# A change to a kernel

A Trainium2 kernel in raw Bass. Each change is traced through the code before it is run; then its result is given, and at the end why.

## The inputs

From the reference program:

~~~python
kernel_name = 'mk_decoder_preln_d2_seqx_r4_ca5b38'
~~~

The reference program's inputs, by name, type and shape:

~~~text
x: float32 [8, 112, 512]
ctx_2048: float32 [8, 375, 512]
mask_Bx1xSxS_fk0: float32 [8, 1, 112, 112]
mask_BxS2_bk0: bool [8, 375]
L0_attn_Wq: float32 [512, 32, 64]
L0_attn_bq: float32 [32, 64]
L0_attn_Wk: float32 [512, 8, 64]
L0_attn_bk: float32 [8, 64]
L0_attn_Wv: float32 [512, 8, 64]
L0_attn_bv: float32 [8, 64]
L0_attn_Wo: float32 [32, 64, 512]
L0_attn_bo: float32 [512]
L0_attn_sinks: float32 [32]
L0_xattn_Wq: float32 [512, 512]
L0_xattn_Wk: float32 [512, 512]
L0_xattn_Wv: float32 [512, 512]
L0_xattn_Wo: float32 [512, 512]
L0_xattn_gate: float32 [1, 32, 1, 1]
L0_ffn_router_logits: float32 [512, 8]
L0_ffn_gating_einsum: float32 [8, 2, 512, 512]
L0_ffn_linear: float32 [8, 512, 512]
L0_ffn_per_expert_scale: float32 [8]
L0_ffn_router_scale: float32 [512]
L1_attn_Wq: float32 [2048, 512]
L1_attn_Wk_down: float32 [64, 512]
L1_attn_Wk_up: float32 [512, 64]
L1_attn_Wv_down: float32 [96, 512]
L1_attn_Wv_up: float32 [512, 96]
L1_attn_k_anchor: float32 [512]
L1_attn_v_anchor: float32 [512]
L1_attn_Wo: float32 [512, 2048]
L1_ffn_amp_w: float32 [512, 512]
L1_ffn_amp_b: float32 [512]
L1_ffn_ph_w: float32 [512, 512]
L1_ffn_ph_b: float32 [512]
L1_ffn_ent_w: float32 [2, 512, 2048]
L1_ffn_ent_b: float32 [2, 2048]
L1_ffn_ent_pw: float32 [2, 2048, 512]
L1_ffn_ent_pb: float32 [2, 512]
L1_ffn_path_w: float32 [2, 2, 512, 512]
L1_ffn_path_b: float32 [2, 2, 512]
L1_ffn_phase: float32 [2, 2, 512]
L1_ffn_ln3_g: float32 [2, 512]
L1_ffn_ln3_b: float32 [2, 512]
L1_ffn_ln4_g: float32 [2, 512]
L1_ffn_ln4_b: float32 [2, 512]
~~~

## The kernel

This version passes the check below. Parts that the changes do not touch are left out, as marked.

~~~python
from contextlib import ExitStack
import numpy as np
import concourse.bass as bass
from concourse import mybir
F32 = mybir.dt.float32
U8 = mybir.dt.uint8
ALU = mybir.AluOpType
ACT = mybir.ActivationFunctionType
AX = mybir.AxisListType
NBATCH = 8
S = 112
D = 512
SC = 375
KC = 125
UB = 2
NU = NBATCH // UB
UT = UB * S
# ... lines 18 to 32 left out
    def activation(self, o, i, f, **k):
        return self.of(size(i))
    def memset(self, o, v):
        return self.of(size(o))
    def tensor_copy(self, o, i):
        return self.of(size(o))
    def tensor_reduce(self, o, i, *_, **k):
        return self.of(size(i))
    def tensor_scalar(self, o, i, *_, **k):
        return self.of(size(i))
    def tensor_tensor(self, o, i, j, *_, **k):
        return self.of(size(o))
    def scalar_tensor_tensor(self, o, i, s, j, *_, **k):
        return self.of(size(o))
    def reciprocal(self, o, i):
        return self.of(size(i))
    def bn_stats(self, o, i):
        return self.of(size(i))
    def bn_aggr(self, o, i):
        return self.of(size(i))
# ... lines 53 to 59 left out
        self.queue, self.issue, self.after = queue, issue, after
# ... lines 61 to 63 left out
class Queue:
    def __init__(self, name, sem):
        self.name, self.sem, self.ops = name, sem, []
# ... lines 67 to 74 left out
class Load:
    def __init__(self, queue, sem, issues, after, mb=0.0):
# ... lines 77 to 101 left out
def count(queues):
# ... lines 103 to 106 left out
    for q in queues:
        n = 0
        for op in q.ops:
            if op.sem is q.sem and op.used:
                n += 1
                op.value = n
def play(engine, queue):
    seen = {}
    for op in queue.ops:
# ... lines 116 to 125 left out
        if op.sem is not queue.sem:
# ... lines 127 to 133 left out
        at = sum(p.shape[1] for p in parts)
# ... lines 135 to 156 left out
    c1, s1 = np.cos(ang), np.sin(ang)
# ... lines 158 to 175 left out
NCST = CONSTS.shape[1]
COLS = {"bq": (0, 16), "bk": (16, 4), "rscale": (20, 4), "kanch": (24, 4), "wr": (28, 32), "entb": (60, 32)}
NCOL = 92
ROWS = {"bv": (0, 512), "bo": (512, 512), "sinks": (1024, 32), "gate": (1056, 32), "pes": (1088, 8),
# ... lines 180 to 183 left out
WSLOTS = 10
LEAD = 8000
# ... lines 186 to 190 left out
def program(nc, a, out, stop=9):
    with ExitStack() as ctx:
        def sb(name, shape, dt=F32):
            return ctx.enter_context(nc.sbuf_tensor(name, shape, dt))
        def sem(name):
            return ctx.enter_context(nc.semaphore(name))
        PS = ctx.enter_context(nc.psum_tensor("PS", [128, 8, 512], F32))
        x = sb("x", [128, NBATCH, D])
        xT = sb("xT", [128, 4, NBATCH * S])
        W = sb("W", [128, WSLOTS, 2048])
        R = sb("R", [128, RSIZE])
        cst = sb("cst", [128, NCST])
        col = sb("col", [128, NCOL])
        row = sb("row", [128, NROW])
        st = sb("st", [128, NBATCH, 6])
        mv = sb("mv", [128, NBATCH, 2])
# ... lines 207 to 212 stand in the diff
        act = Queue("act", sem("s_act"))
# ... lines 214 to 216 left out
        def load(name, pairs, *after, q=sp):
            return Load(q, sem("d_" + name), [
                (lambda e, d=d, s=s: e.dma_start(d, s)) for d, s in pairs], after,
                sum(d.shape[0] * size(d) * 4e-6 for d, s in pairs))
        def last():
            return [q.ops[-1] for q in (pe, dve, act, pool) if q.ops]
        def C(name, lo=0, hi=128):
            at, n = CST[name]
            return cst[lo:hi, at:at + n]
        def CL(name):
            at, n = COLS[name]
            return col[:, at:at + n]
        def RW(name, hi=S):
# ... lines 230 to 232 left out
        def mm(o, l, r, start, stop_, *after):
            work[0] += 4 * size(o)
            return pe(lambda e: e.matmul(o, l, r, start=start, stop=stop_), *after)
# ... lines 236 to 238 left out
        free = [None] * 8
        def pick(banks):
            return min(banks, key=lambda n: when(free[n]))
        LOADS[0] = 0.0
# ... lines 243 to 248 stand in the diff
        read_x = [None] * NBATCH
        ncount = [0]
        def norm(b, deps, src=None, dst=None):
            src = x[0:S, b, :] if src is None else src
            k = ncount[0] % 2
            ncount[0] += 1
            dst_, w = (xn[0:S, k, :], xn_free[k]) if dst is None else (dst, None)
            o1 = dve(lambda e: e.bn_stats(st[0:S, b, :], src), deps)
            o2 = dve(lambda e: e.bn_aggr(mv[0:S, b, :], st[0:S, b, :]), o1)
            o3 = dve(lambda e: e.tensor_scalar(veps[0:S, b:b + 1], mv[0:S, b, 1:2], 1e-5, None, ALU.add), o2)
            o4 = pool(lambda e: e.tensor_tensor(rstd[0:S, b:b + 1], veps[0:S, b:b + 1], mhalf[0:S, 0:1],
                                                ALU.pow), o3, c_mh)
# ... lines 261 to 282 stand in the diff
        xT_free = [None] * NBATCH
        x_ready = [l_x[b // UB] for b in range(NBATCH)]
        def wload(name, slot, src, n, *after):
            return load(name, [(W[:, slot:slot + n, :], src)], *after)
# ... lines 287 to 293 left out
        at = [0]
        def carve(n):
            o = at[0]
            at[0] += n
            assert at[0] <= RSIZE, at[0]
            return R[:, o:o + n]
# ... lines 300 to 303 left out
        SS = carve(2 * 1792).rearrange("p (z n) -> p z n", z=2)
# ... lines 305 to 309 left out
        any0 = [4, 5, 6, 7]
# ... lines 311 to 316 left out
        def rope(bank, ba, bb, cos, sin, da, db, w_out, mmop):
            T4 = t4_buf[0]
            A = PS[:, bank, 0:UT].rearrange("p (b n) -> p b n", b=UB)
# ... lines 320 to 491 left out
        def weave(main, fill, share, lead=LEAD, anyb=(4, 5, 6, 7)):
# ... lines 493 to 517 left out
        def chain(*gens):
            for g in gens:
                yield from g
        def prep(u, banks, extra=None):
            got = []
            for i in range(UB):
                b = u * UB + i
                o5, k, v = norm(b, [x_ready[b]])
                read_x[b] = o5
                if extra:
                    extra(b)
                got.append((b, v, o5, k))
            for b, v, o5, k in got:
                yield [o5]
                put_t(b, v, [o5], pick(banks), k)
            yield [xT_ready[b]]
# ... lines 534 to 536 left out
        for _ in chain(prep(0, any0, add_bo), prep(1, any0, add_bo), project0(0, list(range(8)))):
            pass
        for u in range(NU):
            fill = []
            if u + 2 < NU:
# ... lines 542 to 547 stand in the diff
            last_q0 = [done for done in xT_free]
            l_xw = [wload(f"wx{n}", n, a["wx"][:, n:n + 1, :], 1, last_q0) for n in range(4)]
# ... lines 550 to 560 left out
            SX = carve(2 * 896).rearrange("p (z n) -> p z n", z=2)
# ... lines 562 to 572 left out
            t128 = sb("t128", [128, 128])
            Wx = [W[:, n, :].rearrange("p (k n) -> p k n", k=4) for n in range(4)]
# ... lines 575 to 581 stand in the diff
            qx_free = [None, None]
# ... lines 583 to 677 left out
            def attendx(b):
# ... lines 679 to 691 left out
                def scores(n):
# ... lines 693 to 717 left out
                    else:
# ... lines 719 to 735 left out
                        if par == 1:
# ... lines 737 to 745 stand in the diff
                        got = []
                        for half in range(2):
                            bank = pick(anyx)
                            slot = px_n[0] % 8
                            px_n[0] += 1
                            for h in range(4):
                                e_ = half * 4 + h
                                t = tr(PS[0:S, bank, h * S:(h + 1) * S], SX[0:S, zz, e_ * S:(e_ + 1) * S], S,
                                       o5, free[bank])
                            oe = evac(half, PX[0:S, slot, :], PS[0:S, bank, 0:448], t, px_free[slot])
# ... lines 756 to 770 stand in the diff
                    got = []
                    for t_ in range(3):
                        bank = pick(anyx)
                        slot = px_n[0] % 8
# ... lines 775 to 780 left out
                        free[bank] = oe
# ... lines 782 to 788 stand in the diff
                            oe, slot = got[t_]
# ... lines 790 to 812 left out
                    d6 = dve(lambda e: e.tensor_tensor(OX[0:S, c * 128:(c + 1) * 128],
                                                       OX[0:S, c * 128:(c + 1) * 128], t128[0:S, :], ALU.add),
                             d5, d3)
# ... lines 816 to 829 stand in the diff
                    t = tr(PS[:, bank, c * S:(c + 1) * S], OX[0:S, c * 128:(c + 1) * 128], S, state["o"], free[bank])
# ... lines 831 to 841 left out
                free[bk2] = xa
# ... lines 843 to 850 stand in the diff
                    fills.append(context(b + 1))
# ... lines 852 to 861 stand in the diff
            rt = sb("rt", [128, 12, 64])
# ... lines 863 to 881 stand in the diff
                ssq.append(o)
# ... lines 883 to 930 left out
            cw = dve(lambda e: e.tensor_tensor(r8(11), r8(7), RW("pes").unsqueeze(1).to_broadcast([S, 8, 8]),
                                               ALU.mult), d)
# ... lines 933 to 938 stand in the diff
            for e_ in range(8):
                Wg = W[:, 3 * (e_ % 2):3 * (e_ % 2) + 2, :].rearrange("p a (k n) -> p (a k) n", k=2)
                Wl = W[:, 3 * (e_ % 2) + 2, :].rearrange("p (k n) -> p k n", k=4)
                for h in range(2):
# ... lines 943 to 945 left out
                    for c in range(4):
# ... lines 947 to 957 left out
                        o2 = dve(lambda e, bu=bu, zs=zs, z=z, c=c: e.tensor_tensor(
                            GA[:, z, c, :], GS[:, zs, :], PS[:, bu, 0:448], ALU.mult), o1, o, ga_free[z], f_dve)
# ... lines 960 to 965 stand in the diff
                        for k in range(4):
# ... lines 967 to 969 left out
                        oa = dve(lambda e, bank=bank, b=b, sc=sc: e.scalar_tensor_tensor(
                            x[0:S, b, :], PS[0:S, bank, :], sc, x[0:S, b, :], ALU.mult, ALU.add), o, cw, accd[b])
# ... lines 972 to 982 stand in the diff
            LQ = carve(2 * 16 * UT).rearrange("p (z c a n) -> p z c a n", z=2, c=8, a=2)
# ... lines 984 to 988 left out
            LS = carve(2 * 896).rearrange("p (z n) -> p z n", z=2)
# ... lines 990 to 1008 stand in the diff
            lt_free = [None]
            def projectl(u):
# ... lines 1011 to 1042 left out
                yield
                for c in range(8):
# ... lines 1045 to 1051 stand in the diff
                    yield
                l_done[u] = (kr, vr, qr)
# ... lines 1054 to 1059 stand in the diff
            def attendl(u):
                z = u % 2
                kr, vr, qr = l_done[u]
                todo = [(i, g) for i in range(UB) for g in range(2)]
                state = {}
                def scores(n):
# ... lines 1066 to 1068 left out
                    for j in range(4):
                        for ab in range(2):
                            for r in range(2):
                                ro = slice(64 * r, 64 * r + 64)
                                o = mm(PS[0:S, 2 * zz + r, j * S:(j + 1) * S], LQ[ro, z, 4 * g + j, ab, tk],
# ... lines 1074 to 1080 stand in the diff
                        PS[0:S, 2 * zz:2 * zz + 2, 0:448].rearrange("p r (j n) -> p r j n", j=4),
                        C("causal", 0, S).unsqueeze(1).unsqueeze(1).to_broadcast([S, 2, 4, S]), ALU.add),
                        o, lss_free[zz], f_dve)
# ... lines 1084 to 1102 stand in the diff
                        bank = pick(anyl)
                        slot = lp_n[0] % 4
                        lp_n[0] += 1
                        for j in range(4):
                            h = 4 * r + j
                            t = tr(PS[0:S, bank, j * S:(j + 1) * S], LS[0:S, zz, h * S:(h + 1) * S], S, o4, free[bank])
# ... lines 1109 to 1114 stand in the diff
                        yield oe
# ... lines 1116 to 1121 left out
                        d3 = dve(lambda e, r=r, bank=bank: e.tensor_tensor(
                            LO[0:S, r * 512:(r + 1) * 512].rearrange("p (h n) -> p h n", h=4),
                            PS[0:S, bank, :].rearrange("p (h n) -> p h n", h=4),
                            sm[:, 2, 4 * r:4 * r + 4].unsqueeze(2).to_broadcast([S, 4, 128]), ALU.mult),
# ... lines 1126 to 1132 stand in the diff
                        yield dd[half]
# ... lines 1134 to 1142 left out
                    lo_free[0] = t
# ... lines 1144 to 1150 stand in the diff
                             o, x_ready[b])
# ... lines 1152 to 1184 stand in the diff
            l_c5 = [None] * 8
# ... lines 1186 to 1214 stand in the diff
                    bank = pick(any5)
# ... lines 1216 to 1219 left out
                    sv = S5[0:S, z, :]
# ... lines 1221 to 1227 stand in the diff
                                                   accum_out=s5[0:S, b, 2:3]), o)
# ... lines 1229 to 1257 left out
                for b in range(NBATCH + 1):
                    if b < NBATCH:
# ... lines 1260 to 1270 stand in the diff
                            yield l_ent[l, j]
                        for m in range(4):
                            o = mm(PS[:, m, :], wT[:, m * 128:(m + 1) * 128], pw, k == 0, k == 15, l_ent[l, j],
# ... lines 1274 to 1280 stand in the diff
                        elif kk == 3:
# ... lines 1282 to 1289 left out
                    free[4] = oe
# ... lines 1291 to 1304 stand in the diff
            else:
                weave(readout(), products(), SHARE5)
        if stop >= 6:
# ... lines 1308 to 1310 left out
            H = carve(NBATCH * D).rearrange("p (b n) -> p b n", b=NBATCH)
# ... lines 1312 to 1343 stand in the diff
                        o = mm(PS[0:S, bank, :], xT[:, k, b * S:(b + 1) * S], w[:, k, :], k == 0, k == 3,
                               xT_ready[b], l_ap, free[bank])
# ... lines 1346 to 1380 stand in the diff
                p1 = W[:, 5 + l, :].rearrange("p (k n) -> p k n", k=4)
                m0 = rb(f"ph{l}0", 128).unsqueeze(1).to_broadcast([128, 4, D])
                m1_ = rb(f"ph{l}1", 128).unsqueeze(1).to_broadcast([128, 4, D])
                d0 = dve(lambda e: e.tensor_tensor(p0, p0, m0, ALU.mult), mod, l_pw[l])
                q0 = dve(lambda e: e.tensor_tensor(p1, p1, m1_, ALU.mult), mod, l_pw[l])
                wp = dve(lambda e: e.tensor_tensor(p0, p0, p1, ALU.add), d0, q0)
                d0 = pool(lambda e: e.tensor_tensor(rb(f"pb{l}0"), rb(f"pb{l}0"), rb(f"ph{l}0"), ALU.mult), mod, l_rb)
# ... lines 1388 to 1401 stand in the diff
                r1 = pool(lambda e: e.tensor_tensor(y, hb, rb(bias), ALU.add), hr[b], y_free[z], wd)
                bank = b % 4
                for k in range(4):
                    o = mm(PS[0:S, bank, :], xT[:, k, b * S:(b + 1) * S], w[:, k, :], k == 0, k == 3,
                           xT_ready[b], wd, free[bank])
                xT_free[b] = o
                r2 = dve(lambda e: e.tensor_tensor(y, PS[0:S, bank, :], y, ALU.add), o, r1)
                free[bank] = r2
                o1 = dve(lambda e: e.bn_stats(st[0:S, b, :], y), r2)
                o2 = dve(lambda e: e.bn_aggr(mv[0:S, b, :], st[0:S, b, :]), o1)
                o3 = dve(lambda e: e.tensor_scalar(veps[0:S, b:b + 1], mv[0:S, b, 1:2], 1e-5, None, ALU.add), o2)
                o4 = pool(lambda e: e.tensor_tensor(rstd[0:S, b:b + 1], veps[0:S, b:b + 1], mhalf[0:S, 0:1],
                                                    ALU.pow), o3, c_mh)
                return l, part, b, z, o4
            def finish(l, part, b, z, o4):
                hb = H[0:S, b, :]
                y = TS[0:S, z, :]
                gn, bn = (f"g3{l}", f"b3{l}") if part == 0 else (f"g4{l}", f"b4{l}")
                o5 = dve(lambda e: e.tensor_scalar(y, y, mv[0:S, b, 0:1], rstd[0:S, b:b + 1], ALU.subtract,
                                                   ALU.mult), o4)
                r3 = dve(lambda e: e.tensor_tensor(y, y, rb(gn), ALU.mult), o5, l_rb)
                r4 = pool(lambda e: e.tensor_tensor(hb, y, rb(bn), ALU.add), r3, xT_ready[b])
                y_free[z] = r4
                hr[b] = r4
# ... lines 1426 to 1443 stand in the diff
        count(queues)
        block = ctx.enter_context(nc.Block())
        @block.sync
        def _(e):
            play(e, sp)
            for s_ in stores:
                e.wait_ge(s_.sem, s_.value)
# ... lines 1451 to 1481 left out
    ln = i["L0_ffn_linear"].reshape(8, 4, 128, 512).transpose(0, 2, 1, 3)
# ... lines 1483 to 1528 left out
~~~

## The check

Each version is built for the chip and then run in the instruction-level simulator with its race detector on. The run must end, and the outputs must be finite and agree with the reference within bounds. A version can fail by a data race, a semaphore race, a deadlock, NaN or inf, wrong values, a read of memory that it has not written, or a refusal by the build. The simulator fills memory that was never written with NaN and refuses most reads of bytes that still belong to an earlier tile.

## Change 1, to the kernel above

~~~diff
--- before.py
+++ after.py
@@ -207,6 +207,7 @@
         rstd = sb("rstd", [128, NBATCH])
         veps = sb("veps", [128, NBATCH])
         mhalf = sb("mhalf", [128, 16])
+        pad = sb("pad", [128, 4])
         xn = sb("xn", [128, 2, D])
         pe = Queue("pe", sem("s_pe"))
         dve = Queue("dve", sem("s_dve"))
@@ -243,6 +244,7 @@
         l_c = load("cst", [(cst[:, :], a["consts"]), (col[:, :], a["cols"]), (row[:, :], a["rows"])])
         l_x = [load(f"x{u}", [(x[0:S, u * UB:(u + 1) * UB, :], a["x"][:, u * UB:(u + 1) * UB, :])])
                for u in range(NU)]
+        c_pad = pool(lambda e: e.memset(pad[:, :], 0.0))
         c_mh = pool(lambda e: e.memset(mhalf[:, :], -0.5))
         xn_free = [None, None]
         xT_ready = [None] * NBATCH
@@ -261,22 +263,25 @@
             o5 = dve(lambda e: e.tensor_scalar(dst_, src, mv[0:S, b, 0:1], rstd[0:S, b:b + 1],
                                                ALU.subtract, ALU.mult), o4, w)
             return o5, k, dst_
-        def norm_t(b, deps, bank, src=None):
-            o5, k, v = norm(b, deps, src)
-            read_x[b] = o5
-            return put_t(b, v, [o5], bank, k)
-        def put_t(b, v, deps, bank, k=None, eng=None):
+        def stats(b, deps):
+            o1 = dve(lambda e: e.bn_stats(st[0:S, b, :], x[0:S, b, :]), deps)
+            o2 = dve(lambda e: e.bn_aggr(mv[0:S, b, :], st[0:S, b, :]), o1)
+            return dve(lambda e: e.tensor_scalar(veps[0:S, b:b + 1], mv[0:S, b, 1:2], 1e-5, None, ALU.add), o2)
+        def scaled(b, deps):
+            k = ncount[0] % 2
+            ncount[0] += 1
+            v = xn[0:S, k, :]
+            o5 = dve(lambda e: e.tensor_scalar(v, x[0:S, b, :], mv[0:S, b, 0:1], rstd[0:S, b:b + 1],
+                                               ALU.subtract, ALU.mult), deps, xn_free[k])
+            return o5, k, v
+        def put_t(b, v, deps, bank, k=None):
             for c in range(4):
                 t = tr(PS[:, bank, c * S:(c + 1) * S], v[:, c * 128:(c + 1) * 128], S, deps, free[bank], l_c)
             if k is not None:
                 xn_free[k] = t
-            e_ = act if eng is None else eng
             src_ = PS[:, bank, 0:4 * S].rearrange("p (c n) -> p c n", c=4)
             dst_ = xT[:, :, b * S:(b + 1) * S]
-            if e_ is act:
-                o = act(lambda e: e.activation(dst_, src_, ACT.Copy), t, xT_free[b])
-            else:
-                o = dve(lambda e: e.tensor_copy(dst_, src_), t, xT_free[b])
+            o = act(lambda e: e.activation(dst_, src_, ACT.Copy), t, xT_free[b])
             free[bank] = o
             xT_ready[b] = o
             return o
@@ -542,6 +547,8 @@
                 fill.append(prep(u + 2, any0, add_bo))
             if u + 1 < NU:
                 fill.append(project0(u + 1, any0))
+            elif stop >= 2:
+                fill.append(prep(0, any0))
             weave(attend0(u), chain(*fill), SHARE0)
         if stop >= 2:
             fence = last()
@@ -575,7 +582,7 @@
             l_mk = load("mask", [(MK[0:S], a["mask"])], fence)
             o_tg = act(lambda e: e.activation(tg[:, :], RW("gate", 128), ACT.Tanh), fence)
             ones_x = pool(lambda e: e.memset(VX[0:S, :, :, :, 16:17], 1.0), fence)
-            f_dve = dve(lambda e: e.tensor_copy(veps[0:1, 0:1], veps[0:1, 0:1]), fence)
+            f_dve = dve(lambda e: e.tensor_copy(pad[0:1, 0:1], pad[0:1, 2:3]), fence, c_pad)
             l_ct = [None] * NBATCH
             ct_free = [None, None]
             kc_free = [None, None]
@@ -737,9 +744,8 @@
                             qm_free[c % 2] = o
                             masks(c + 2)
                         state[n] = ops
-                def values(n):
+                def turned(n):
                     c, kind = tasks[n]
-                    pvb = 6 + c % 2
                     if kind == 0:
                         zz = c % 2
                         o5 = state[n]
@@ -756,15 +762,7 @@
                             free[bank] = oe
                             got.append((oe, slot))
                         sx_free[zz] = t
-                        for half in range(2):
-                            oe, slot = got[half]
-                            yield oe
-                            for h in range(4):
-                                ln = 4 * half + h
-                                o = mm(PS[0:S, pvb, ln * 17:ln * 17 + 17], PX[0:S, slot, h * S:(h + 1) * S],
-                                       VX[0:S, z, i, 8 * c + ln, :], True, True, oe, ones_x, free[pvb])
-                            px_free[slot] = o
-                        return
+                        return got
                     par = kind - 1
                     zz = (c * 2 + par) % 2
                     ops = state[n]
@@ -782,7 +780,24 @@
                         got.append((oe, slot))
                         yield
                     p_free[zz] = t
-                    yield oe
+                    return got
+                def values(n):
+                    c, kind = tasks[n]
+                    pvb = 6 + c % 2
+                    got = turn[n]
+                    if kind == 0:
+                        for half in range(2):
+                            oe, slot = got[half]
+                            yield oe
+                            for h in range(4):
+                                ln = 4 * half + h
+                                o = mm(PS[0:S, pvb, ln * 17:ln * 17 + 17], PX[0:S, slot, h * S:(h + 1) * S],
+                                       VX[0:S, z, i, 8 * c + ln, :], True, True, oe, ones_x, free[pvb])
+                            px_free[slot] = o
+                        return
+                    par = kind - 1
+                    ops = state[n]
+                    yield got[2][0]
                     for r in range(4):
                         ln = 2 * r + par
                         for t_ in range(3):
@@ -816,14 +831,17 @@
                     state["o"] = d6
                 masks(0)
                 masks(1)
-                for n in range(len(tasks) + 1):
+                turn = {}
+                for n in range(len(tasks) + 2):
                     if n < len(tasks):
                         if tasks[n][1] == 0:
                             yield qm_done[tasks[n][0] % 2]
                         yield from scores(n)
-                    if n >= 1:
+                    if 1 <= n <= len(tasks):
                         yield state[n - 1]
-                        yield from values(n - 1)
+                        turn[n - 1] = yield from turned(n - 1)
+                    if n >= 2:
+                        yield from values(n - 2)
                 yield state["o"]
                 bank = pick(anyx)
                 for c in range(4):
@@ -843,8 +861,8 @@
                 x_ready[b] = xa
                 kc_free[zc] = px_free[(px_n[0] - 1) % 8]
                 qx_free[z] = px_free[(px_n[0] - 1) % 8]
-            for _ in chain(prep(0, anyx), projectx(0), context(0)):
-                pass
+            weave(projectx(0), context(0), 1.5)
+            moe_stats = []
             for b in range(NBATCH):
                 fills = []
                 if b + 1 < NBATCH:
@@ -852,10 +870,12 @@
                 if b % UB == 0 and b // UB + 1 < NU:
                     fills += [prep(b // UB + 1, anyx), projectx(b // UB + 1)]
                 weave(attendx(b), chain(*fills), SHAREX if len(fills) > 1 else 0.5 * SHAREX)
+                if b == NBATCH - 2:
+                    l_e0 = wload("we0", 0, a["we"][0], 3, pe.ops[-1])
+                moe_stats.append(stats(b, x_ready[b]))
         if stop >= 3:
             fence = last()
             at[0] = 0
-            ACC = carve(NBATCH * D).rearrange("p (b n) -> p b n", b=NBATCH)
             GA = carve(2 * 4 * 448).rearrange("p (z c n) -> p z c n", z=2, c=4)
             GS = carve(2 * 448).rearrange("p (z n) -> p z n", z=2)
             sq = carve(D)
@@ -863,19 +883,25 @@
             wr2 = sb("wr2", [128, 4, 8])
             ss8 = sb("ss8", [128, 8])
             f_act = act(lambda e: e.activation(sq[0:1, 0:1], cst[0:1, 0:1], ACT.Copy), fence)
-            f_dve = dve(lambda e: e.tensor_copy(veps[0:1, 0:1], veps[0:1, 0:1]), fence)
+            f_dve = dve(lambda e: e.tensor_copy(pad[0:1, 0:1], pad[0:1, 2:3]), fence, c_pad)
             l_we = [None] * 8
             def load_e(x_, *after):
                 l_we[x_] = wload(f"we{x_}", 3 * (x_ % 2), a["we"][x_], 3, *after)
-            load_e(0, fence)
+            l_we[0] = l_e0
             load_e(1, fence)
+            o4 = pool(lambda e: e.tensor_tensor(rstd[0:S, 0:8], veps[0:S, 0:8], mhalf[0:S, 0:8], ALU.pow),
+                      moe_stats, c_mh, fence)
+            normed = {0: scaled(0, [o4, x_ready])}
             wr_o = [dve(lambda e, k=k: e.tensor_scalar(
                 wr2[:, k, :], CL("wr")[:, 8 * k:8 * k + 8], CL("rscale")[:, k:k + 1], None, ALU.mult))
                 for k in range(4)][-1]
             ssq = []
             for b in range(NBATCH):
-                norm_t(b, [x_ready[b], fence], 4 + b % 2)
-                k = (ncount[0] - 1) % 2
+                if b + 1 < NBATCH:
+                    normed[b + 1] = scaled(b + 1, o4)
+                o5, k, v = normed[b]
+                read_x[b] = o5
+                put_t(b, v, [o5], (b + 2) % 8, k)
                 o = act(lambda e, b=b, k=k: e.activation(sq[0:S, :], xn[0:S, k, :], ACT.Square,
                                                          accum_out=ss8[0:S, b:b + 1]), read_x[b], f_act, ssq[-1:])
                 xn_free[k] = [xn_free[k], o]
@@ -933,6 +959,16 @@
             gs_free, ga_free = [None, None], [None, None]
             accd = list(x_ready)
             nb = [0]
+            LQS, LOS = [6, 7, 8, 2], [0, 9, 3, 4]
+            l_lq, l_lo = [None] * 4, [None] * 4
+            def load_l(n, *after):
+                l_lq[n] = wload(f"w1q{n}", LQS[n], a["w1q"][:, n:n + 1, :], 1, *after)
+            def load_lo(n, *after):
+                l_lo[n] = wload(f"w1o{n}", LOS[n], a["w1o"][:, n:n + 1, :], 1, *after)
+            if stop >= 4:
+                for n in range(3):
+                    load_l(n, fence)
+                load_lo(1, fence)
             def nbank():
                 nb[0] += 1
                 return nb[0] % 8
@@ -960,6 +996,9 @@
                         free[bu] = o2
                         gs_free[zs] = o2
                         ga.append(o2)
+                    if e_ == 7:
+                        for n in range(4):
+                            xT_free[4 * h + n] = o
                     for i in range(4):
                         b = h * 4 + i
                         bank = nbank()
@@ -972,11 +1011,18 @@
                         free[bank] = oa
                         accd[b] = oa
                     ga_free[z] = o
+                    if e_ == 7:
+                        for n in range(4):
+                            x_ready[4 * h + n] = accd[4 * h + n]
+                    if (e_, h) == (7, 0) and stop >= 4:
+                        l_prep = prep(0, list(range(8)))
+                        next(l_prep)
                 if e_ + 2 < 8:
                     load_e(e_ + 2, o)
-            for b in range(NBATCH):
-                x_ready[b] = accd[b]
-                xT_free[b] = o
+                if e_ == 6 and stop >= 4:
+                    load_l(3, o)
+                    l_ls = load("w1s", [(W[:, 1, 0:1664], a["w1s"])], o)
+                    load_lo(0, o)
         if stop >= 4:
             fence = last()
             at[0] = 0
@@ -990,19 +1036,18 @@
             LP = carve(4 * 448).rearrange("p (z n) -> p z n", z=4)
             LO = carve(1024)
             LOT = carve(8 * S).rearrange("p (t n) -> p t n", t=8)
-            ls = sb("ls", [128, 2, 3, 8])
-            l_lq = [wload(f"w1q{n}", n, a["w1q"][:, n:n + 1, :], 1, fence) for n in range(4)]
-            l_ls = load("w1s", [(W[:, 8, 0:1664], a["w1s"])], fence)
-            l_lo = wload("w1o", 4, a["w1o"], 4, fence)
+            ls = sb("ls", [128, 3, 3, 8])
+            load_lo(2, fence)
+            load_lo(3, fence)
             f_act = act(lambda e: e.activation(LT[0:1, 0, 0:1], cst[0:1, 0:1], ACT.Copy), fence)
-            f_dve = dve(lambda e: e.tensor_copy(veps[0:1, 0:1], veps[0:1, 0:1]), fence)
-            f_pool = pool(lambda e: e.memset(veps[0:1, 1:2], 0.0), fence)
-            Wlq = W[:, 0:4, :].rearrange("p a (c k n) -> p (a c) k n", c=2, k=4)
-            Wlo = W[:, 4:8, :].rearrange("p a (t n) -> p (a t) n", n=D)
-            kd_w = W[:, 8, 0:256].rearrange("p (k n) -> p k n", k=4)
-            vd_w = W[:, 8, 256:640].rearrange("p (k n) -> p k n", k=4)
-            ku_w = W[0:64, 8, 640:1152]
-            vu_w = W[0:96, 8, 1152:1664]
+            f_dve = dve(lambda e: e.tensor_copy(pad[0:1, 0:1], pad[0:1, 2:3]), fence, c_pad)
+            f_pool = pool(lambda e: e.memset(pad[0:1, 1:2], 0.0), fence)
+            Wlq = [W[:, n, :].rearrange("p (c k n) -> p c k n", c=2, k=4) for n in LQS]
+            Wlo = [W[:, n, :].rearrange("p (t n) -> p t n", n=D) for n in LOS]
+            kd_w = W[:, 1, 0:256].rearrange("p (k n) -> p k n", k=4)
+            vd_w = W[:, 1, 256:640].rearrange("p (k n) -> p k n", k=4)
+            ku_w = W[0:64, 1, 640:1152]
+            vu_w = W[0:96, 1, 1152:1664]
             l_free = [None, None]
             anyl = [4, 5, 6, 7]
             l_done = [None] * NU
@@ -1045,7 +1090,7 @@
                     bank = pick(anyl)
                     for ab in range(2):
                         for k in range(4):
-                            o = mm(PS[:, bank, ab * UT:(ab + 1) * UT], Wlq[:, c, k, ab * 128:ab * 128 + 128],
+                            o = mm(PS[:, bank, ab * UT:(ab + 1) * UT], Wlq[c // 2][:, c % 2, k, ab * 128:ab * 128 + 128],
                                    xT[:, k, tok], k == 0, k == 3, xr, l_lq[c // 2], free[bank])
                     qr[c] = rope(bank, 0.0, 0.0, C("l1cos"), C("l1sin"), LQ[:, z, c, 0, :], LQ[:, z, c, 1, :],
                                  [l_free[z], f_pool], o)
@@ -1054,6 +1099,7 @@
                 for i in range(UB):
                     xT_free[u * UB + i] = o
             lss_free, lp_free = [None, None], [None] * 4
+            sm_free = [None] * 3
             lo_free, lot_free = [None], [None]
             lp_n = [0]
             scale1 = float(np.float32(1.0) / np.sqrt(np.float32(128)))
@@ -1074,7 +1120,7 @@
                                        LK[ro, z, g, ab, tk], ab == 0, ab == 1, qr[4 * g + j], kr[g],
                                        free[2 * zz + r])
                         yield
-                    sm = ls[0:S, zz]
+                    sm = ls[0:S, n % 3]
                     v3 = LS[0:S, zz, :].rearrange("p (h n) -> p h n", h=8)
                     o1 = dve(lambda e: e.tensor_tensor(
                         LS[0:S, zz, :].rearrange("p (r j n) -> p r j n", r=2, j=4),
@@ -1084,19 +1130,17 @@
                     for r in range(2):
                         free[2 * zz + r] = o1
                     o2 = dve(lambda e: e.tensor_reduce(sm[:, 0, :], v3, AX.X, ALU.max, negate=True), o1,
-                             lss_free[zz])
+                             sm_free[n % 3])
                     o3 = dve(lambda e: e.tensor_scalar(sm[:, 1, :], sm[:, 0, :], scale1, None, ALU.mult), o2)
                     for h in range(8):
                         o4 = act(lambda e, h=h: e.activation(
                             v3[:, h, :], v3[:, h, :], ACT.Exp, bias=sm[:, 1, h:h + 1], scale=scale1,
                             accum_out=sm[:, 2, h:h + 1]), o3, f_act)
                     state[n] = o4
-                def values(n):
-                    i, g = todo[n]
-                    b = u * UB + i
+                def turned(n):
                     zz = n % 2
                     o4 = state[n]
-                    sm = ls[0:S, zz]
+                    sm = ls[0:S, n % 3]
                     rc = dve(lambda e: e.reciprocal(sm[:, 2, :], sm[:, 2, :]), o4)
                     got = []
                     for r in range(2):
@@ -1109,6 +1153,13 @@
                         oe = evac(r, LP[0:S, slot, :], PS[0:S, bank, 0:448], t, lp_free[slot])
                         free[bank] = oe
                         got.append((oe, slot))
+                    lss_free[zz] = t
+                    return got, rc
+                def values(n):
+                    i, g = todo[n]
+                    b = u * UB + i
+                    got, rc = turn[n]
+                    sm = ls[0:S, n % 3]
                     dd = []
                     for r in range(2):
                         oe, slot = got[r]
@@ -1126,7 +1177,7 @@
                             o, rc, lo_free[0])
                         free[bank] = d3
                         dd.append(d3)
-                    lss_free[zz] = [t, d3]
+                    sm_free[n % 3] = d3
                     lastpv = o
                     oes = []
                     for half in range(2):
@@ -1144,7 +1195,7 @@
                     yield oes
                     bo_ = pick(anyl)
                     for c in range(8):
-                        o = mm(PS[0:S, bo_, :], LOT[:, c, :], Wlo[:, g * 8 + c, :], c == 0, c == 7, oes, l_lo,
+                        o = mm(PS[0:S, bo_, :], LOT[:, c, :], Wlo[2 * g + c // 4][:, c % 4, :], c == 0, c == 7, oes, l_lo,
                                free[bo_])
                     lot_free[0] = o
                     xa = dve(lambda e: e.tensor_tensor(x[0:S, b, :], x[0:S, b, :], PS[0:S, bo_, :], ALU.add),
@@ -1152,33 +1203,46 @@
                     free[bo_] = xa
                     x_ready[b] = xa
                     return lastpv
-                for n in range(5):
+                turn = {}
+                for n in range(6):
                     if n < 4:
                         yield [free[2 * (n % 2)], free[2 * (n % 2) + 1]]
                         yield from scores(n)
-                    if n >= 1:
+                    if 1 <= n <= 4:
                         yield state[n - 1]
-                        lp = yield from values(n - 1)
+                        turn[n - 1] = turned(n - 1)
+                    if n >= 2:
+                        lp = yield from values(n - 2)
                 l_free[z] = lp
-            for _ in chain(prep(0, anyl), projectl(0)):
+            for _ in chain(l_prep, projectl(0)):
                 pass
+            l_ent = {}
+            def load_ent(l, j, *after):
+                l_ent[l, j] = load(f"ent{l}{j}", [(W[:, j, :], a["entwT"][l][:, j, :]),
+                                                  (W[:, 4 + j, :], a["entpw"][l][:, j, :])], *after)
             for u in range(NU):
                 fill = chain(prep(u + 1, anyl), projectl(u + 1)) if u + 1 < NU else iter(())
                 weave(attendl(u), fill, SHAREL)
+                if u == NU - 2 and stop >= 5:
+                    load_ent(0, 1, pe.ops[-1])
+                    load_ent(0, 2, pe.ops[-1])
         if stop >= 5:
             fence = last()
             at[0] = 0
             C5 = carve(2 * 1500).rearrange("p (z k n) -> p z k n", z=2, k=4)
             M5 = carve(2 * 1536).rearrange("p (z t n) -> p z t n", z=2, t=3)
             MF = carve(3000).rearrange("p (b n) -> p b n", b=8)
-            NB = carve(3000).rearrange("p (b n) -> p b n", b=8)
+            NB = carve(2 * SC).rearrange("p (z n) -> p z n", z=2)
+            T5 = carve(2 * D).rearrange("p (k n) -> p k n", k=2)
             S5 = carve(2 * SC).rearrange("p (z n) -> p z n", z=2)
             P5 = carve(2 * 3 * S).rearrange("p (z t n) -> p z t n", z=2, t=3)
             mu = carve(8 * SC // 4).bitcast(U8)
-            keep = at[0]
+            keep = max(at[0], 13312)
+            at[0] = keep
             BC = carve(2 * D).rearrange("p (k n) -> p k n", k=2)
             RA = carve(6 * D).rearrange("p (k n) -> p k n", k=6)
             s5 = sb("s5", [128, 8, 4])
+            f_act = act(lambda e: e.activation(MF[0:1, 0, 0:1], cst[0:1, 0:1], ACT.Copy), fence)
             scale5 = float(np.float32(1.0) / np.sqrt(np.float32(512)))
             any5 = [5, 6, 7]
             c5_free = [None] * 2
@@ -1186,29 +1250,44 @@
             def load5(b):
                 l_c5[b] = load(f"c5{b}", [(C5[:, b % 2], a["ctxT"][b]), (M5[0:KC, b % 2], a["ctx"][b])],
                                fence, c5_free[b % 2])
-            l_ent = {}
-            def load_ent(l, j, *after):
-                l_ent[l, j] = load(f"ent{l}{j}", [(W[:, j, :], a["entwT"][l][:, j, :]),
-                                                  (W[:, 4 + j, :], a["entpw"][l][:, j, :])], *after)
             l_mu = load("mu", [(mu[0:S, :], a["cmask"])], fence)
             load5(0)
             load_ent(0, 0, fence)
-            load_ent(0, 1, fence)
             load5(1)
-            load_ent(0, 2, fence)
             load_ent(0, 3, fence)
             l_ra = load("rows2a", [(RA, a["rows2"][:, 0:6, :])], fence)
             m1 = dve(lambda e: e.tensor_copy(MF[0:S, :, :], mu[0:S, :].rearrange("p (b n) -> p b n", b=8)),
                      l_mu, fence)
-            m2 = dve(lambda e: e.tensor_scalar(NB[0:S, :, :], MF[0:S, :, :], -1.0, 1e30, ALU.add, ALU.mult), m1)
             m3 = dve(lambda e: e.tensor_reduce(s5[0:S, :, 3], MF[0:S, :, :], AX.X, ALU.max), m1)
             s5_free = [None, None]
             p5_free = [None, None]
+            def cos_sin(v, s_, c_, scale, ops, w=None):
+                hi = v.shape[0]
+                o1 = act(lambda e: e.activation(s_, v, ACT.Sin, scale=scale / 2), ops, w, fence)
+                o2 = act(lambda e: e.activation(c_, v, ACT.Abs), ops, w, fence)
+                o3 = act(lambda e: e.activation(c_, c_, ACT.Sin, bias=C("halfpi", 0, hi), scale=-scale / 2), o2)
+                o4 = dve(lambda e: e.tensor_tensor(c_, c_, s_, ALU.subtract), o3, o1)
+                o5 = dve(lambda e: e.tensor_tensor(c_, c_, s_, ALU.mult), o4)
+                return dve(lambda e: e.tensor_scalar(v, c_, 2.0, 1.0, ALU.mult, ALU.add), o5)
+            mod = []
             def readout():
                 pend = {}
+                def modes():
+                    for n in range(4):
+                        ph = RA[:, 2 + n, :]
+                        u = T5[:, 0, :]
+                        d = dve(lambda e, ph=ph: e.tensor_scalar(u, ph, float(1 / (2 * np.pi)), 12582912.0, ALU.mult,
+                                                                 ALU.add), l_ra, mod[-1:])
+                        d = dve(lambda e: e.tensor_scalar(u, u, -12582912.0, None, ALU.add), d)
+                        d = dve(lambda e, ph=ph: e.scalar_tensor_tensor(ph, u, -6.28125, ph, ALU.mult, ALU.add), d)
+                        d = dve(lambda e, ph=ph: e.scalar_tensor_tensor(
+                            ph, u, -float(2 * np.pi - 6.28125), ph, ALU.mult, ALU.add), d)
+                        mod.append(cos_sin(ph, u, T5[:, 1, :], 1.0, d))
                 def scores5(b):
                     z = b % 2
                     o5, k, v = norm(b, [x_ready[b]])
+                    m2 = dve(lambda e: e.tensor_scalar(NB[0:S, z, :], MF[0:S, b, :], -1.0, 1e30, ALU.add, ALU.mult),
+                             m1)
                     yield o5
                     put_t(b, v, [o5], pick(any5), k)
                     yield [xT_ready[b], l_c5[b]]
@@ -1221,7 +1300,7 @@
                     o = dve(lambda e: e.tensor_tensor(sv, PS[0:S, bank, 0:SC], MF[0:S, b, :], ALU.mult), o, m2,
                             s5_free[z])
                     free[bank] = o
-                    o = dve(lambda e: e.tensor_tensor(sv, sv, NB[0:S, b, :], ALU.add), o)
+                    o = dve(lambda e: e.tensor_tensor(sv, sv, NB[0:S, z, :], ALU.add), o)
                     o = dve(lambda e: e.tensor_reduce(s5[0:S, b, 0:1], sv, AX.X, ALU.max, negate=True), o)
                     o = dve(lambda e: e.tensor_scalar(s5[0:S, b, 1:2], s5[0:S, b, 0:1], scale5, None, ALU.mult), o)
                     o = act(lambda e: e.activation(sv, sv, ACT.Exp, bias=s5[0:S, b, 1:2], scale=scale5,
@@ -1260,11 +1339,13 @@
                         yield from scores5(b)
                     if b >= 1:
                         yield from values5(b - 1)
+                    if b == 6:
+                        modes()
             wc_done = [None, None]
             def products():
                 for l in range(2):
                     for k in range(16):
-                        j, kk = divmod(k, 4)
+                        j, kk = (1, 2, 0, 3)[k // 4], k % 4
                         wT = W[:, j, kk * D:(kk + 1) * D]
                         pw = W[:, 4 + j, kk * D:(kk + 1) * D]
                         if kk == 0:
@@ -1274,7 +1355,7 @@
                                    free[m], fence)
                             if m % 2:
                                 yield
-                        eb = CL("entb")[:, 16 * l + k:16 * l + k + 1].to_broadcast([128, S])
+                        eb = CL("entb")[:, 16 * l + 4 * j + kk:16 * l + 4 * j + kk + 1].to_broadcast([128, S])
                         o = mm(PS[0:S, 4, :], eb, pw, k == 0, k == 15, free[4])
                         if kk == 3 and l == 0:
                             load_ent(1, j, o)
@@ -1291,14 +1372,13 @@
                     got.append(oe)
                     wc_done[l] = got
                     yield
-            l_rest = []
+            l_rest = {}
             def load_rest(j, *after):
                 if j == 0:
-                    l_rest.append(load("ampph", [(W[:, 0, :], a["ampph"][:, 0, :]), (W[:, 4, :], a["ampph"][:, 1, :])],
-                                       *after))
+                    l_rest[0] = load("ampph", [(W[:, 0, :], a["ampph"][:, 0, :]), (W[:, 4, :], a["ampph"][:, 1, :])], *after)
                 elif j < 3:
-                    l_rest.append(load(f"path{j}", [(W[:, j, :], a["pathw"][j - 1][:, 0, :]),
-                                                    (W[:, 4 + j, :], a["pathw"][j - 1][:, 1, :])], *after))
+                    l_rest[j] = load(f"path{j}", [(W[:, j, :], a["pathw"][j - 1][:, 0, :]),
+                                                  (W[:, 4 + j, :], a["pathw"][j - 1][:, 1, :])], *after)
             if stop == 5:
                 for _ in readout():
                     pass
@@ -1312,32 +1392,28 @@
             TS = carve(4 * D).rearrange("p (k n) -> p k n", k=4)
             assert at[0] <= keep
             f_act = act(lambda e: e.activation(TS[0:1, 0, 0:1], cst[0:1, 0:1], ACT.Copy), fence)
-            f_dve = dve(lambda e: e.tensor_copy(veps[0:1, 0:1], veps[0:1, 0:1]), fence)
-            f_pool = pool(lambda e: e.memset(veps[0:1, 1:2], 0.0), fence)
+            f_dve = dve(lambda e: e.tensor_copy(pad[0:1, 0:1], pad[0:1, 2:3]), fence, c_pad)
+            f_pool = pool(lambda e: e.memset(pad[0:1, 1:2], 0.0), fence)
             l_rb = load("rows2b", [(RB, a["rows2"][:, 6:20, :])], fence)
-            l_ap, *l_pw = l_rest
+            l_ap, l_pw = l_rest[0], [l_rest[1], l_rest[2]]
             def rb(name, hi=S):
                 n = ROW2.index(name)
                 return RA[0:hi, n, :] if n < 6 else RB[0:hi, n - 6, :]
             def amp(b):
                 return W[0:S, 3 + 4 * (b // 4), (b % 4) * D:(b % 4 + 1) * D]
-            def cos_sin(v, s_, c_, scale, ops, w=None):
-                hi = v.shape[0]
-                o1 = act(lambda e: e.activation(s_, v, ACT.Sin, scale=scale / 2), ops, w, f_act)
-                o2 = act(lambda e: e.activation(c_, v, ACT.Abs), ops, w, f_act)
-                o3 = act(lambda e: e.activation(c_, c_, ACT.Sin, bias=C("halfpi", 0, hi), scale=-scale / 2), o2)
-                o4 = dve(lambda e: e.tensor_tensor(c_, c_, s_, ALU.subtract), o3, o1)
-                o5 = dve(lambda e: e.tensor_tensor(c_, c_, s_, ALU.mult), o4)
-                return dve(lambda e: e.tensor_scalar(v, c_, 2.0, 1.0, ALU.mult, ALU.add), o5)
+            def entering(b):
+                put_t(b, normed[b][2], [normed[b][0]], 4 + b % 2, normed[b][1])
             hr = [None] * NBATCH
+            pre = [None] * NBATCH
+            y_free = [None] * 4
             Wa = W[:, 0, :].rearrange("p (k n) -> p k n", k=4)
             Wp_ = W[:, 4, :].rearrange("p (k n) -> p k n", k=4)
-            normed = {0: norm(0, [x_ready[0]])}
-            for b in range(NBATCH):
+            normed = {0: norm(0, [x_ready[0]]), 1: norm(1, [x_ready[1]])}
+            def amp_phase(b):
                 if b + 1 < NBATCH:
-                    normed[b + 1] = norm(b + 1, [x_ready[b + 1]])
-                o5, k, v = normed[b]
-                put_t(b, v, [o5], 4 + b % 2, k)
+                    entering(b + 1)
+                if b + 2 < NBATCH:
+                    normed[b + 2] = norm(b + 2, [x_ready[b + 2]])
                 got = []
                 for bank, w in ((2 * (b % 2), Wa), (2 * (b % 2) + 1, Wp_)):
                     for k in range(4):
@@ -1346,35 +1422,28 @@
                     got.append((o, bank))
                 xT_free[b] = o
                 (oa, ba), (op, bp) = got
-                d1 = dve(lambda e, b=b, ba=ba: e.tensor_tensor(amp(b), PS[0:S, ba, :], rb("ampb"), ALU.add),
+                d1 = dve(lambda e: e.tensor_tensor(amp(b), PS[0:S, ba, :], rb("ampb"), ALU.add),
                          oa, l_ra, fence)
                 free[ba] = d1
-                d2 = dve(lambda e, b=b, bp=bp: e.tensor_tensor(H[0:S, b, :], PS[0:S, bp, :], rb("phb"), ALU.add), op)
+                d2 = dve(lambda e: e.tensor_tensor(H[0:S, b, :], PS[0:S, bp, :], rb("phb"), ALU.add), op)
                 free[bp] = d2
-                a1 = act(lambda e, b=b: e.activation(amp(b), amp(b), ACT.Sigmoid), d1)
-                a2 = act(lambda e, b=b: e.activation(H[0:S, b, :], H[0:S, b, :], ACT.Tanh), d2)
+                pre[b] = (d1, d2)
+            def bounded(b):
+                a1 = act(lambda e: e.activation(amp(b), amp(b), ACT.Sigmoid), pre[b][0])
+                a2 = act(lambda e: e.activation(H[0:S, b, :], H[0:S, b, :], ACT.Tanh), pre[b][1])
                 hr[b] = [a1, a2]
             cs_free = [None, None]
-            for b in range(NBATCH):
+            def wave(b):
                 z = b % 2
-                a3 = cos_sin(H[0:S, b, :], TS[0:S, 2 * z, :], TS[0:S, 2 * z + 1, :], float(np.pi), hr[b], cs_free[z])
+                if b == 4:
+                    y_free[:] = [list(cs_free)] * 4
+                    cs_free[:] = [xT_free[7], xT_free[7]]
+                room = TS if b < 4 else W[:, 0, :].rearrange("p (k n) -> p k n", k=4)
+                a3 = cos_sin(H[0:S, b, :], room[0:S, 2 * z, :], room[0:S, 2 * z + 1, :], float(np.pi), hr[b],
+                             cs_free[z])
                 cs_free[z] = a3
-                hr[b] = pool(lambda e, b=b: e.tensor_tensor(H[0:S, b, :], H[0:S, b, :], amp(b), ALU.mult),
+                hr[b] = pool(lambda e: e.tensor_tensor(H[0:S, b, :], H[0:S, b, :], amp(b), ALU.mult),
                              a3, hr[b])
-            for l in range(2):
-                bcomb = pool(lambda e, l=l: e.tensor_tensor(rb(f"entpb{l}"), BC[0:S, l, :], rb(f"entpb{l}"), ALU.add),
-                             wc_done[l], l_rb)
-            PH = RA[:, 2:6, :]
-            G4 = W[:, 3, :].rearrange("p (k n) -> p k n", k=4)
-            G4b = W[:, 7, :].rearrange("p (k n) -> p k n", k=4)
-            magic = 12582912.0
-            c1 = 6.28125
-            c2 = float(2 * np.pi - 6.28125)
-            d = dve(lambda e: e.tensor_scalar(G4, PH, float(1 / (2 * np.pi)), magic, ALU.mult, ALU.add), l_ra, hr)
-            d = dve(lambda e: e.tensor_scalar(G4, G4, -magic, None, ALU.add), d)
-            d = dve(lambda e: e.scalar_tensor_tensor(PH, G4, -c1, PH, ALU.mult, ALU.add), d)
-            d = dve(lambda e: e.scalar_tensor_tensor(PH, G4, -c2, PH, ALU.mult, ALU.add), d)
-            mod = cos_sin(PH, G4, G4b, 1.0, d)
             wp_done = []
             def paths(l):
                 p0 = W[:, 1 + l, :].rearrange("p (k n) -> p k n", k=4)
@@ -1388,14 +1457,25 @@
                 d1 = pool(lambda e: e.tensor_tensor(rb(f"pb{l}1"), rb(f"pb{l}1"), rb(f"ph{l}1"), ALU.mult), mod)
                 d2 = pool(lambda e: e.tensor_tensor(rb(f"pb{l}0"), rb(f"pb{l}0"), rb(f"pb{l}1"), ALU.add), d0, d1)
                 wp_done.append([wp, d2])
-            y_free = [cs_free] * 4
+            entering(0)
+            for b in range(4):
+                amp_phase(b)
+                bounded(b)
+            for b in range(4, NBATCH):
+                amp_phase(b)
+                wave(b - 4)
+            for b in range(4, NBATCH):
+                bounded(b)
+            for l in range(2):
+                bcomb = pool(lambda e, l=l: e.tensor_tensor(rb(f"entpb{l}"), BC[0:S, l, :], rb(f"entpb{l}"), ALU.add),
+                             wc_done[l], l_rb)
+            paths(0)
             t = [0]
             def product(l, part, b):
                 w = (W[:, 8 + l, :] if part == 0 else W[:, 1 + l, :]).rearrange("p (k n) -> p k n", k=4)
                 wd = [wc_done[l], bcomb] if part == 0 else wp_done[l]
                 bias = f"entpb{l}" if part == 0 else f"pb{l}0"
                 hb = H[0:S, b, :]
-                put_t(b, hb, [hr[b]], 4 + b % 2)
                 z = t[0] % 4
                 t[0] += 1
                 y = TS[0:S, z, :]
@@ -1426,18 +1506,23 @@
                 if (l, part) == (1, 1):
                     x_ready[b] = dve(lambda e: e.tensor_tensor(x[0:S, b, :], x[0:S, b, :], hb, ALU.add),
                                      r4, x_ready[b])
+            steps = [(l, part, b) for l in range(2) for part in range(2) for b in range(NBATCH)]
+            def turn_h(n):
+                b = steps[n][2]
+                put_t(b, H[0:S, b, :], [hr[b]], 4 + b % 2)
+            turn_h(0)
             pend = None
-            for l in range(2):
-                for part in range(2):
-                    if part == 1 and l == 0:
-                        paths(0)
-                    if part == 0 and l == 1:
-                        paths(1)
-                    for b in range(NBATCH):
-                        now_ = product(l, part, b)
-                        if pend:
-                            finish(*pend)
-                        pend = now_
+            for n, step_ in enumerate(steps):
+                if n < 4:
+                    wave(n + 4)
+                if n == 12:
+                    paths(1)
+                if n + 1 < len(steps):
+                    turn_h(n + 1)
+                now_ = product(*step_)
+                if pend:
+                    finish(*pend)
+                pend = now_
             finish(*pend)
         stores = [load(f"out{u}", [(out[:, u * UB:(u + 1) * UB, :], x[0:S, u * UB:(u + 1) * UB, :])],
                        x_ready[u * UB:(u + 1) * UB]) for u in range(NU)]
~~~

### Trace

1. Hunks in order.
 - `pad` [128,4] is added, zeroed on Pool (`c_pad`).
 - `norm_t` goes; `stats` and `scaled` come (st, mv, veps, xn); `put_t` always evacuates on ACT.
 - `prep(0, any0)` is filled in at u=3.
 - The `f_dve` and `f_pool` markers move from `veps` to `pad`.
 - Cross attention: `values` splits into `turned` and `values`, lag 2; the PX slots and banks 6/7 are affected.
 - MoE: `l_e0` early into W slots 0-2, batched rstd, `put_t` banks (b+2)%8, `ACC` dropped, early loads into LQS/LOS slots.
 - MoE end: per-half `xT_free`/`x_ready`, and `l_prep`.
 - Local attention: `ls` gets 3 slots, lag 2, `load_ent(0,1)` and `(0,2)` early.
 - Stage 5: NB becomes 2 slots, `T5`, a new `keep`, a new `f_act` on `MF`, `modes`, product order j = 1,2,0,3.
 - Stage 6: amp, wave and path steps are interleaved.

2. `pad`: `f_dve` reads pad[0:1,2:3], written by `c_pad`, which it waits on. `f_dve` writes column 0 and `f_pool` column 1, so no bytes are shared. The move is needed: `moe_stats` keeps veps live across the MoE fence.

3. Cross attention lag. Each c has kinds 0,1,2 taking 2,3,3 PX slots, 8 in all. Trip n=4 runs scores(4), turned(3), values(2). turned(3) reuses the slots of task 0, whose values(0) ran at n=2, so `px_free` is set. The last trip, n=len+1, runs values(len-1) before `yield state["o"]`. Buffers indexed by par are rewritten by scores(n+3), after values(n) at trip n+2. Whether lines 790 to 812 still use the removed `zz` is not visible. Nothing printed fails.

4. `stats(b, x_ready[b])` rewrites veps[b] on DVE. Did Pool finish its earlier read? The earlier norm's `o5` waited on `o4` and stands before it in the DVE queue. Closed. The batched pow waits on `moe_stats`, `c_mh` and `fence`; `mhalf` has 16 columns and 8 are read.

5. `l_e0` at b=6 overwrites slots 0-2 after `pe.ops[-1]`. context(7) was in the b=6 fills and projectx(3) in the b=4 fills. Only attendx(7) remains; which Wx it reads is in lines left out, and slot 3 is the one spared.

6. MoE banks: b=0..7 use 2..7,0,1. Each transpose waits on a `scaled` result, itself behind the pow, which waits on `fence`, so earlier-stage readers are done. The router's bank lies in omitted lines.

7. Weight slots. Expert e uses 3*(e%2) to +2. After expert 6, slots 2, 1 and 0 are reloaded waiting on `o`, its last matmul. Slots 6,7,8,9 wait on `fence`. Slots 3 and 4 wait on the next fence, after expert 7. `Wlo[2 * g + c // 4][:, c % 4, :]` equals the old index g*8+c; `Wlq[c // 2][:, c % 2]` matches too. At u=2 the entity loads take slots 1,5,2,6: w1s, an idle slot, w1q3 and w1q0, all finished with projectl(3). Output weights in 0,9,3,4 are untouched.

8. At e_=7, `xT_free[4 * h + n] = o` is set before the down matmuls, with `o` the last up-projection matmul. `x_ready` takes `accd` after each half; h=0 is complete before `next(l_prep)` normalises b=0 and 1. Closed.

9. Local `ls`: slot n%3 is reused at n+3, which for n<4 means n=3 on slot 0. `sm_free[0]` is set by values(0) at trip 2, before scores(3). LS is released by the transposes `t`. Closed.

10. Stage 5 space, in words: 3000+3072+3000+750+1024+750+672+750 = 13018, raised to 13312. BC and RA take it to 17408, below the old 14244+4096 = 18340. Stage 6: if RB holds its 14 rows, 4096+7168+2048 = 13312, so `assert at[0] <= keep` holds exactly.

11. The new line `f_act = act(lambda e: e.activation(MF[0:1, 0, 0:1], cst[0:1, 0:1], ACT.Copy), fence)` writes MF, partition 0, b=0, n=0. Who else writes that word? `m1 = dve(lambda e: e.tensor_copy(MF[0:S, :, :], ...), l_mu, fence)` covers partition 0 and every b and n. Is there an order between them?
 - `fence = last()` was taken before `f_act`, so it names the previous ACT operation, not this one.
 - `l_mu` is a load on the sync queue whose only dependency is `fence`.
 - `m1` waits on `l_mu` and `fence` only; `f_act` waits on `fence` only.
 - No DVE operation stands between that fence and `m1` to carry a wait on ACT.

12. Could an indirect path close it? The other markers show the contrast. The old Pool memset of `veps[0:1, 1:2]` was followed by norm(0), whose Pool `o4` sits behind it and whose DVE `o5` waits on `o4` before norm(1) rewrites that word. MF has no such link: `m1` is traced before any scores5 operation. The Trainium skill (overview page) states that the engines run in parallel and synchronise only through semaphores, and that unsynchronised access to the same memory is a hazard. So an ACT write and a DVE write of one word are unordered, and the `m3` read of MF follows only `m1`. The DMA's time makes ACT probably first in practice, but that is timing, not an order.

13. Remaining stage 5: `T5` is first written by DVE after `m1`, which waited on `fence`. Each `modes` trip waits on `mod[-1:]`, and ACT waits on the DVE chain. NB[z] is written and read by DVE only. The product order uses `4 * j + kk` for entb, matching the slot.

14. Stage 6: wave(4) moves its scratch to W slot 0, waiting on `xT_free[7]`, the last amp-phase matmul; `y_free` takes the old `cs_free`, so TS passes over in order. H is ready through `hr`. Closed.

15. Weighing: steps 3, 5 and 6 depend partly on lines not printed and show no fault. Step 11 is a write-write pair on one SBUF word with no semaphore path, on every schedule. The marker word was put in a buffer whose next writer is another engine. The bytes would probably end right, so the race detector should be what fails the run. Forecast: a data race on MF in stage 5.

Verdict before the run: it fails with a data race (chance of passing: 12 in 100).

### Result

The version failed with a data race.

~~~text
RaceCondition: Single-core race (core 0)
WRITE(R) without proper synchronization with prior op WRITE(R) which is Activation instruction #853, but this WRITE is only synchronized with Activation instructions through #852.
Prior Instruction I-15294 : ACT Activation wait:S[s_pool]>=216 out=[dt.float32@R_set+6072:[[18816, 1], [1, 1]]] in=[dt.float32@cst_set:[[1609, 1], [1, 1]], 0, 1, 0] func=ActivationFunctionType.Copy 
Current Instruction I-12780 : DVE TensorCopy wait:S[s_pool]>=216 out=[dt.float32@R_set+6072:[[18816, 112], [1, 3000]]] in=[dt.uint8@R_set+49072:[[75264, 112], [1, 3000]]]  update:S[s_dve]++1
  Fil
~~~

## Trying a fix

Steps 11 and 12 found this fault. `R_set+6072` is `MF`, carved after 3000 and 3072 words. The prior write, Activation #853, is `f_act`; the current DVE TensorCopy is `m1`, synchronized only through #852. The message is cut after "Fil". `m1` must wait on `f_act`, keeping the marker.

~~~diff
--- before.py
+++ after.py
@@ -1258,5 +1258,5 @@
             l_ra = load("rows2a", [(RA, a["rows2"][:, 0:6, :])], fence)
             m1 = dve(lambda e: e.tensor_copy(MF[0:S, :, :], mu[0:S, :].rearrange("p (b n) -> p b n", b=8)),
-                     l_mu, fence)
+                     l_mu, fence, f_act)
             m3 = dve(lambda e: e.tensor_reduce(s5[0:S, :, 3], MF[0:S, :, :], AX.X, ALU.max), m1)
             s5_free = [None, None]
~~~

The wait orders the DVE copy after the ACT write of the shared word, and later MF readers follow `m1`. No cycle arises, since `f_act` waits only on `fence`; no space is added. In stage 6 the marker word in `TS` is next written by `wave(0)`, which waits on later ACT operations through `hr[0]`, so that pair is ordered. The remaining risk is a second fault in stage 6 or in left-out lines that this race hid. Chance of passing: 80 in 100.

The patched version passed the check.

The run confirms that the added wait clears the race; the patched version was not run on a chip. It cures the fault and keeps the marker. What it gives up is the freedom of `m1` to run before the marker. "`m1` must wait on `f_act`" is too strong: the marker could instead write `pad[0:1, 3:4]` after `c_pad`, a word with no printed reader; that variant was not run. The rest of the change was not tested hunk by hunk.

## Why change 1 failed

The deciding rule comes from the message: a write must be synchronised with an earlier write of the same bytes by another engine. Before the change, stage 5 had no marker, so `m1` was the first printed write of this buffer after the fence.

On a chip the hazard is real: the Trainium skill (architecture page) says engines are ordered only by semaphores. If ACT landed last, MF[0,0,0] would hold a constant from `cst` in place of its mask value. The mask load's time makes ACT likely first, which is no guarantee (not run).

The trace in hindsight. The forecast was right for the right cause; steps 11 and 12 decided it, and they hold. Recounted, the sums 13018, 13312, 17408 and 18340 of step 10 hold, and mu's byte offset 49072 is column 12268, which fits the carve order. The pass of the patched version settles the doubts of steps 3, 5 and 6, which rested on left-out lines, as far as the simulator's check goes. Step 10's stage 6 sum assumed RB's 14 rows, which the load of `a["rows2"][:, 6:20, :]` supports. Step 9 counts reuse of `ls` within one `attendl` call only; the next call reuses all three slots, which `sm_free`, kept across the calls, also covers.

To carry over. When a marker instruction is added that writes a word of a working buffer after a fence was taken, check that the next access to that word by another engine is ordered after the marker, by a wait on the marker or on something ordered after it; that fence cannot include it.
